# A change to a kernel

A Trainium2 kernel in raw Bass for eight cores. Each change is traced through the code before it is run; then its result is given, and at the end why.

## The inputs

From the reference program:

~~~python
kernel_name = 'mk_conv_seq_d2_conv_nchw512_66f062'
~~~

The reference program's inputs, by name, type and shape, before any split over the cores:

~~~text
x: float32 [8, 512, 32, 32]
L0_conv_gn_w: float32 [512]
L0_conv_gn_b: float32 [512]
L0_conv_qkv_w: float32 [1536, 512]
L0_conv_qkv_b: float32 [1536]
L0_conv_proj_w: float32 [512, 512]
L0_conv_proj_b: float32 [512]
L1_conv_w_qkv: float32 [512, 1536]
L1_conv_b_qkv: float32 [1536]
L1_conv_w_proj: float32 [512, 512]
L1_conv_b_proj: float32 [512]
~~~

## The kernel

This version passes the check below. Parts that the changes do not touch are left out, as marked.

~~~python
from contextlib import ExitStack
import concourse.bass as bass
from concourse import mybir
F32 = mybir.dt.float32
F32R = mybir.dt.float32r
ALU = mybir.AluOpType
ACT = mybir.ActivationFunctionType
AX_X = mybir.AxisListType.X
P = 128
LAYERS = 2
HEADS = 8
PAIRS = HEADS // 2
BANK = 512
GROUPS = 32
EPS = 1e-6
HI, LO = 0, 1
# ... lines 17 to 56 stand in the diff
        order = [key for key in EARLY[:1]]
        if layer > 0:
            order.append((layer - 1, LAST_SUM))
# ... lines 60 to 66 stand in the diff
            banks[layer, ("pv", g)] = 1
            for keys in zip(*groups_of(g)):
                for key in keys[0] + keys[1]:
                    banks[layer, key] = 0
    for n, key in enumerate([LAST_SUM] + LAST_PROJ):
        banks[LAYERS - 1, key] = n % 2
    return banks
def build(nc, x, w, b, gn, pb, y):
    C, T = x.shape
    KC = C // P
    D = C // HEADS
    SCALE = float(D) ** -0.5
    HALF = T // 2
    NC8 = T // P
    assert D == 64 and KC == 4 and PAIRS == 4 and HALF == BANK and NC8 == BLOCKS
    with ExitStack() as ctx:
        def sb(name, shape, dt=F32):
            return ctx.enter_context(nc.sbuf_tensor(name, shape, dt))
        def sem(name):
            return ctx.enter_context(nc.semaphore(name))
        xs = sb("xs", [P, 2, KC, T], F32R)
        acc = sb("acc", [P, KC, T])
        wt = {n: sb(f"w_{n}", [P, 2, KC, P], F32R) for n in "qk"}
        wv = sb("w_v", [P, 2, KC, 2 * P], F32R)
        wo = [sb(f"w_o{i}", [P, 2, KC, P], F32R) for i in range(2)]
        stage = [sb(f"w_stage{i}", [P, KC, P]) for i in range(2)]
        qs = sb("q_heads", [P, 2, 2, T], F32R)
        ks = sb("k_heads", [P, 2, 2, T], F32R)
        vst = sb("v_pixels", [P, PAIRS, NC8, P])
        pt = sb("probs_t", [P, PT_BUFS, 2, BANK])
# ... lines 97 to 102 stand in the diff
        o_lo = sb("o_lo", [P, BANK], F32R)
        ident = sb("ident", [P, P])
        ident_r = sb("ident_r", [P, P], F32R)
        averager = sb("averager", [P, P])
        ones = sb("ones", [P, D])
        sixty = sb("sixty_fourths", [P, P], F32R)
        bias = sb("bias", [P, LAYERS * PAIRS, 3])
        gnw = sb("gnw", [P, KC])
        gnb = sb("gnb", [P, KC])
        oscale = sb("oscale", [P, LAYERS])
        obias = sb("obias", [P, LAYERS, KC])
        stats = sb("stats", [P, KC, 2, 6])
        moments = sb("moments", [P, KC, 2])
        gmean = sb("gmean", [P, KC])
        cvar = sb("cvar", [P, KC])
        rstd = sb("rstd", [P, KC])
        power = sb("power", [P, KC])
        coef_a = sb("coef_a", [P, KC])
        coef_b = sb("coef_b", [P, KC])
        half_max = sb("half_max", [P, 2, 4, 2])
        row_max = sb("row_max", [P, 4, P], F32R)
        ps_s = [ctx.enter_context(nc.psum_tensor(f"ps_scores{i}", [P, 2, BANK], F32)) for i in range(2)]
        ps_x = ctx.enter_context(nc.psum_tensor("ps_maxima", [P, 2, BANK], F32))
        ps_m = [ctx.enter_context(nc.psum_tensor(f"ps_small{i}", [P, BANK], F32)) for i in range(2)]
        scores_ready = sem("scores_ready")
        exp_done = sem("exp_done")
        pv_done = sem("pv_done")
        summed = sem("summed")
        max_ready = sem("max_ready")
        max_free = sem("max_free")
        row_max_ready = sem("row_max_ready")
        small_free = [sem(f"small_free{i}") for i in range(2)]
        to_act = sem("to_act")
# ... lines 136 to 141 stand in the diff
        w_first = [sem(f"w_first{n}") for n in range(4)]
        stage_ready = [sem(f"stage_ready{i}") for i in range(2)]
        stage_used = [sem(f"stage_used{i}") for i in range(2)]
        w_hi = sem("w_hi")
        w_ready = {n: sem(f"w_ready_{n}") for n in "qkvo"}
        acc_ready = [sem(f"acc_ready{c}") for c in range(KC)]
        acc_done = sem("acc_done")
        out_ready = sem("out_ready")
        stored = sem("stored")
        dve_own = sem("dve_own")
        act_own = sem("act_own")
        m_ready = sem("m_ready")
        moments_ready = sem("moments_ready")
        var_ready = sem("var_ready")
        rstd_ready = sem("rstd_ready")
        coef_ready = sem("coef_ready")
        x_ready = [sem(f"x_ready{n}") for n in range(2)]
        x_hi = [sem(f"x_hi{n}") for n in range(2)]
        x_split = [[sem(f"x_split{half}_{n}") for n in range(2)] for half in range(2)]
        params = sem("params")
        const_ready = sem("const_ready")
        pool_own = sem("pool_own")
        bank = group_banks()
        table = [groups_of(g) for g in range(ROUNDS)]
        KINDS = "qkvo"
        halves = [slice(0, HALF), slice(HALF, T)]
        FIRST_W = [("k", 0), ("q", 0), ("v", 0), ("v", 1)]
        raw = pt[:, 0:KC].rearrange("p c h q -> p c (h q)")
        def late(c):
            return c // (KC // 2)
        def first_w(n):
            return sums[:].rearrange("p n h q -> p (n h q)")[:, n * BANK:(n + 1) * BANK].rearrange("p (k m) -> p k m", k=KC)
        def w_tile(kind, pair, part):
            if kind == "v":
                return wv[:, part, :, pair % 2 * P:(pair % 2 + 1) * P]
            return wo[pair % 2][:, part] if kind == "o" else wt[kind][:, part]
        def passes(layer):
            used = [found for found in WEIGHTS if found[1] < PAIRS or layer + 1 < LAYERS]
            return [(len(WEIGHTS) * layer + n, *found) for n, found in enumerate(used)]
        every_pass = [(n, kind, layer * PAIRS + pair) for layer in range(LAYERS) for n, kind, pair, _ in passes(layer)]
        def additions(layer, g, c):
            return (layer * ROUNDS + g) * (BLOCKS - 1) + max(c, 1)
        block = ctx.enter_context(nc.Block())
        @block.sync
        def _(sp):
# ... lines 187 to 189 left out
            for n, (kind, pair) in enumerate(FIRST_W):
                sp.dma_start(first_w(n).rearrange("p k m -> p (k m)"), w[pair, :, KINDS.index(kind), :]).then_inc(w_first[n], 16)
# ... lines 192 to 195 left out
            for n, kind, g in every_pass:
                if n >= 2:
                    sp.wait_ge(stage_used[n % 2], 1).then_inc(stage_used[n % 2], -1)
                sp.dma_start(stage[n % 2][:].rearrange("p k m -> p (k m)"), w[g, :, KINDS.index(kind), :]).then_inc(stage_ready[n % 2], 16)
# ... lines 200 to 204 left out
        @block.tensor
        def _(pe):
            holder = {}
            def start_small(layer, key):
                n = bank[layer, key]
                pe.wait_ge(small_free[n], 1).then_inc(small_free[n], -1)
                holder[n] = (layer, key)
                return ps_m[n]
# ... lines 213 to 219 stand in the diff
                    pe.wait_ge(w_ready[kind], 1).then_inc(w_ready[kind], -1)
                out = start_small(layer, key)
                terms = [(wl, xl, k) for k in K_ORDER for wl, xl in ((HI, HI), (HI, LO), (LO, HI))]
                for n, (wl, xl, k) in enumerate(terms):
# ... lines 224 to 229 stand in the diff
                if n == 0:
                    pe.wait_ge(w_ready["v"], 2).then_inc(w_ready["v"], -2)
                out = start_small(layer, key)
                terms = [(wl, xl, k) for k in K_ORDER for wl, xl in ((HI, HI), (LO, HI), (HI, LO))]
                for i in range(2):
                    pixels = slice((2 * n + i) * P, (2 * n + i + 1) * P)
# ... lines 236 to 242 stand in the diff
                key_half, qb = divmod(tile, 4)
                if tile == 0:
                    emptied(layer, ("q", p, half))
                if tile % 4 == 0 and half == 0:
                    emptied(layer, ("k", p, key_half))
                queries = slice(half * HALF + qb * P, half * HALF + (qb + 1) * P)
                pe.wait_ge(max_free, 1).then_inc(max_free, -1)
                for h in range(2):
# ... lines 251 to 268 stand in the diff
                for n, (stationary, moving) in enumerate(terms):
                    for h in range(2):
                        rows = slice(h * D, (h + 1) * D)
# ... lines 272 to 283 stand in the diff
                pe.wait_ge(summed, additions(layer, g, NC8 - 1))
# ... lines 285 to 291 stand in the diff
                if half == 0 and part == 0:
                    pe.wait_ge(w_ready["o"], 1).then_inc(w_ready["o"], -1)
                if part == 0:
                    pe.wait_ge(o_split, 1).then_inc(o_split, -1)
                out = start_small(layer, key)
                for n, (wl, o) in enumerate(((HI, o_hi), (HI, o_lo), (LO, o_hi))):
                    last = nc.tensor.matmul(out[:], wo[p % 2][:, wl, part, :], o[:], start=n == 0, stop=n == 2)
                last.then_inc(to_dve, 1)
            def group_mean(key):
                pe.wait_ge(moments_ready, 1).then_inc(moments_ready, -1)
                n = bank[key]
                pe.wait_ge(small_free[n], 1).then_inc(small_free[n], -1)
                nc.tensor.matmul(ps_m[n][:, 0:2 * KC], averager[:], moments[:].rearrange("p c s -> p (c s)"), start=True, stop=True).then_inc(to_dve, 1)
            def group_var(key):
                pe.wait_ge(moments_ready, 1).then_inc(moments_ready, -1)
                n = bank[key]
                pe.wait_ge(small_free[n], 1).then_inc(small_free[n], -1)
                nc.tensor.matmul(ps_m[n][:, 0:KC], averager[:], cvar[:], start=True, stop=True).then_inc(to_dve, 1)
            def run(layer, key):
                if key[0] in "qk":
# ... lines 312 to 319 stand in the diff
                    project_out(layer, key)
            pe.wait_ge(const_ready, 1)
            group_mean(("norm", "mean"))
            group_var(("norm", "var"))
            for layer in range(LAYERS):
                run(layer, EARLY[0])
                if layer > 0:
                    run(layer - 1, LAST_SUM)
                run(layer, EARLY[1])
                if layer > 0:
# ... lines 330 to 357 stand in the diff
        @block.scalar
        def _(act):
            def own(instruction):
                instruction.then_inc(act_own, 1)
                act.wait_ge(act_own, 1).then_inc(act_own, -1)
# ... lines 363 to 375 stand in the diff
                nc.scalar.activation((qs if kind == "q" else ks)[:, pair % 2, HI, halves[half]], ps_m[bank[layer, key]][:], ACT.Identity,
                                     bias=bias_at(layer, pair, "qk".index(kind))).then_inc(hi_out, 1)
            def keep_v(layer, key):
                _, two, i = key
                n = bank[layer, key]
# ... lines 381 to 395 stand in the diff
            def round_o(layer, g):
                act.wait_ge(o_divided, 1).then_inc(o_divided, -1)
                nc.scalar.activation(o_hi[:], o_sum[:], ACT.Identity, bias=bias_at(layer, g // 2, 2)).then_inc(o_hi_out, 1)
            def take(layer, key):
                if key[0] in "qk":
# ... lines 401 to 410 stand in the diff
                                     scale=oscale[:, layer:layer + 1]).then_inc(out_ready if layer + 1 == LAYERS else x_ready[late(c)], 1)
            def normalise(half, c):
                nc.scalar.activation(raw[:, c, halves[half]], acc[:, c, halves[half]], ACT.Identity, bias=coef_b[:, c:c + 1], scale=coef_a[:, c:c + 1]).then_inc(x_ready[late(c)], 1)
            def round_w(kind, pair, source):
                nc.scalar.activation(w_tile(kind, pair, HI), source, ACT.Copy).then_inc(w_hi, 1)
            for n, (kind, pair) in enumerate(FIRST_W):
                act.wait_ge(w_first[n], 16)
                round_w(kind, pair, first_w(n))
            act.wait_ge(coef_ready, 1)
# ... lines 420 to 451 stand in the diff
        @block.vector
        def _(dve):
# ... lines 454 to 460 stand in the diff
                if tile == 7:
                    dve.wait_ge(max_free, 1)
                    nc.vector.tensor_tensor(row_max[:].rearrange("p q (h d) -> p (q h) d", d=D), half_max[:, 0].rearrange("p q h -> p (q h)").unsqueeze(2).to_broadcast([P, 8, D]),
                                            half_max[:, 1].rearrange("p q h -> p (q h)").unsqueeze(2).to_broadcast([P, 8, D]), ALU.max).then_inc(row_max_ready, 1)
            def rest_qk(layer, key):
                kind, pair, half = key
                n = bank[layer, key]
                part = (qs if kind == "q" else ks)[:, pair % 2]
# ... lines 469 to 480 stand in the diff
                nc.vector.scalar_tensor_tensor(out=o_lo[:], in0=o_sum[:], scalar=bias[:, layer * PAIRS + g // 2, 2:3], in1=o_hi[:].bitcast(F32),
                                               op0=ALU.add, op1=ALU.subtract).then_inc(o_split, 1)
            def add_projection(layer, key):
                _, g, part = key
                half = g % 2
                n = bank[layer, key]
                dve.wait_ge(to_dve, 1).then_inc(to_dve, -1)
                add = nc.vector.tensor_tensor(acc[:, part, halves[half]], ps_m[n][:], acc[:, part, halves[half]], ALU.add)
                if g < ROUNDS - 2:
                    add.then_inc(small_free[n], 1)
                else:
                    own(add)
                    dve.sem_inc(small_free[n], 1)
                    dve.sem_inc(acc_done, 1)
# ... lines 495 to 502 stand in the diff
                c, half = n // 2, n % 2
                nc.vector.bn_stats(stats[:, c, half, :], acc[:, c, half * HALF:(half + 1) * HALF]).then_inc(dve_own, 1)
            def channel_moments():
                dve.wait_ge(dve_own, 2 * KC).then_inc(dve_own, -2 * KC)
                for c in range(KC):
                    last = nc.vector.bn_aggr(moments[:, c, :], stats[:, c])
                last.then_inc(moments_ready, 1)
            def last_step():
                dve.wait_ge(dve_own, 1).then_inc(dve_own, -1)
            def group_mean():
                dve.wait_ge(to_dve, 1).then_inc(to_dve, -1)
                n = bank[("norm", "mean")]
                own(nc.vector.tensor_copy(gmean[:], ps_m[n][:, 0:2 * KC].rearrange("p (c s) -> p c s", s=2)[:, :, 0]))
                dve.sem_inc(small_free[n], 1)
            def deviation():
                nc.vector.tensor_tensor(cvar[:], moments[:, :, 0], gmean[:], ALU.subtract).then_inc(dve_own, 1)
            def deviation_squared():
                last_step()
                nc.vector.tensor_tensor(cvar[:], cvar[:], cvar[:], ALU.mult).then_inc(dve_own, 1)
            def channel_variance():
                last_step()
                nc.vector.tensor_tensor(cvar[:], cvar[:], moments[:, :, 1], ALU.add).then_inc(moments_ready, 1)
            def group_variance():
                dve.wait_ge(to_dve, 1).then_inc(to_dve, -1)
                n = bank[("norm", "var")]
                own(nc.vector.tensor_scalar(rstd[:], ps_m[n][:, 0:KC], EPS, None, ALU.add))
                dve.sem_inc(small_free[n], 1)
                dve.sem_inc(var_ready, 1)
            def coefficients():
                dve.wait_ge(rstd_ready, 1)
                nc.vector.tensor_tensor(coef_a[:], rstd[:], gnw[:], ALU.mult).then_inc(dve_own, 1)
                last_step()
                nc.vector.tensor_tensor(coef_b[:], gmean[:], coef_a[:], ALU.mult).then_inc(dve_own, 1)
                last_step()
                nc.vector.tensor_tensor(coef_b[:], gnb[:], coef_b[:], ALU.subtract).then_inc(coef_ready, 1)
            def split_first(half, c):
                nc.vector.tensor_scalar(xs[:, HI, c, halves[half]], acc[:, c, halves[half]], coef_a[:, c:c + 1], coef_b[:, c:c + 1],
                                        ALU.mult, ALU.add).then_inc(x_hi[late(c)], 1)
            def split_hi(half, c):
                dve.wait_ge(x_ready[late(c)], 1).then_inc(x_ready[late(c)], -1)
                nc.vector.tensor_copy(xs[:, HI, c, halves[half]], acc[:, c, halves[half]]).then_inc(x_hi[late(c)], 1)
# ... lines 544 to 548 left out
            own(nc.vector.memset(oscale[:, 1:2], 1.0))
            for n in range(2):
                dve.sem_inc(small_free[n], 1)
            dve.sem_inc(max_free, 1)
            dve.wait_ge(const_ready, 1)
            nc.vector.tensor_copy(ident_r[:], ident[:])
            nc.vector.tensor_scalar(sixty[:], averager[:], 0.0, 1.0 / D, ALU.mult, ALU.add)
# ... lines 556 to 567 left out
            own(nc.vector.tensor_scalar(obias[:, 0, :], obias[:, 0, :], oscale[:, 0:1], None, ALU.mult))
            for half in range(2):
                for c in range(KC):
                    split_first(half, c)
                    if late(c):
# ... lines 573 to 583 stand in the diff
                        add_projection(layer - 1, key)
                    for c in range(KC):
                        split_hi(1, c)
# ... lines 587 to 620 stand in the diff
        def _(pool):
            def own(instruction):
# ... lines 623 to 634 stand in the diff
            def rest_w(kind, pair, source):
                pool.wait_ge(w_hi, 1).then_inc(w_hi, -1)
                own(nc.gpsimd.tensor_tensor(w_tile(kind, pair, LO), source, w_tile(kind, pair, HI).bitcast(F32), ALU.subtract))
                pool.sem_inc(w_ready[kind], 1)
# ... lines 639 to 642 left out
            own(nc.gpsimd.memset(ident[:], 0.0))
            own(nc.gpsimd.affine_select(out=ident[:], in_=ident[:], compare_op=ALU.not_equal, fill=1.0, base=0,
                                        pattern=[[-1, P]], channel_multiplier=1))
            own(nc.gpsimd.memset(averager[:], 1.0 / per_group))
            by_group = averager[:].rearrange("p (g m) -> p g m", m=per_group)
            own(nc.gpsimd.affine_select(out=by_group, in_=by_group, compare_op=ALU.is_ge, fill=0.0, base=0,
# ... lines 649 to 651 left out
            own(nc.gpsimd.memset(power[:], -0.5))
            for n, (kind, pair) in enumerate(FIRST_W):
                rest_w(kind, pair, first_w(n))
            inverse_root()
            for half in range(2):
# ... lines 657 to 671 stand in the diff
                            rest_x(half, c, acc)
def kernel(x, L0_conv_gn_w, L0_conv_gn_b, L0_conv_qkv_w, L0_conv_qkv_b, L0_conv_proj_w, L0_conv_proj_b,
           L1_conv_w_qkv, L1_conv_b_qkv, L1_conv_w_proj, L1_conv_b_proj):
    import numpy as np
    import concourse.bacc as bacc
    from concourse.bass_utils import run_bass_kernel_spmd
    B, C, H, W = x.shape
# ... lines 679 to 697 left out
    aps = [nc.dram_tensor(n, a.shape, mybir.dt.from_np(a.dtype), kind="ExternalInput").ap() for n, a in cores[0].items()]
    y = nc.dram_tensor("y", (C, H * W), F32, kind="ExternalOutput").ap()
# ... lines 700 to 702 left out
~~~

## The check

Each version is built for the chip and then run in the instruction-level simulator with its race detector on. The run must end, and the outputs must be finite and agree with the reference within bounds. A version can fail by a data race, a semaphore race, a deadlock, NaN or inf, wrong values, a read of memory that it has not written, or a refusal by the build. The simulator fills memory that was never written with NaN and refuses most reads of bytes that still belong to an earlier tile.

## Change 1, to the kernel above

~~~diff
--- before.py
+++ after.py
@@ -17,40 +17,44 @@
 K_ORDER = (0, 2, 1, 3)
 ROUNDS = 2 * PAIRS
 BLOCKS = 8
-STEPS = ROUNDS * BLOCKS
+STEPS = 4
 PT_BUFS = 6
-MAXIMA = [(0,), (1, 2), (3,), (4, 5), (6, 7), (), (), ()]
+TILES = 8
+def tiles_of(g, step):
+    if step < STEPS - 1:
+        found = [(g + 1, 2 * step + 2), (g + 1, 2 * step + 3)]
+    else:
+        found = [(g + 2, 0), (g + 2, 1)]
+    return [tile for tile in found if tile[0] < ROUNDS]
 def groups_of(g):
     p, half = divmod(g, 2)
-    before, after = [[] for _ in range(BLOCKS)], [[] for _ in range(BLOCKS)]
+    before, after = [[] for _ in range(STEPS)], [[] for _ in range(STEPS)]
     if g > 0:
-        before[2].append(("sum", g - 1))
-    if g + 1 < ROUNDS:
-        before[6].append(("m", g + 1))
-        if g > 0:
+        after[0].append(("sum", g - 1))
+        if g + 1 < ROUNDS:
             for part in range(4):
-                after[4 + part].append(("proj", g - 1, part))
-        if half == 0 and p + 1 < PAIRS:
-            before[1].append(("k", p + 1, 0))
-            before[3].append(("k", p + 1, 1))
-            before[5].append(("q", p + 1, 0))
-        if half == 1:
-            before[1].append(("q", p + 1, 1))
-        if g in (1, 3):
-            for n in range(2):
-                before[3 + 2 * n].append(("v", 1, g - 1 + n))
-    else:
-        after[3].append(("proj", g - 1, 0))
-        before[4].append(("proj", g - 1, 1))
-        after[4].append(("proj", g - 1, 2))
-        before[5].append(("proj", g - 1, 3))
+                (after if part % 2 else before)[2 + part // 2].append(("proj", g - 1, part))
+        else:
+            before[2].append(("proj", g - 1, 0))
+            after[2] += [("proj", g - 1, 1), ("proj", g - 1, 2)]
+            before[3].append(("proj", g - 1, 3))
+    if half == 0 and p + 1 < PAIRS:
+        before[0].append(("k", p + 1, 0))
+        before[1].append(("k", p + 1, 1))
+        after[1].append(("q", p + 1, 0))
+    if half == 1 and p + 1 < PAIRS:
+        before[0].append(("q", p + 1, 1))
+    if g in (1, 3):
+        before[1].append(("v", 1, g - 1))
+        after[1].append(("v", 1, g))
     return before, after
 EARLY = [("k", 0, 0), ("q", 0, 0)]
-FRONT = [("v", 0, 0, 0), 1, ("v", 0, 1, 2), 3, ("k", 0, 1), ("v", 0, 2, 4), 5, ("v", 0, 3, 6), 7, ("q", 0, 1), ("m", 0)]
+FRONT = [(("v", 0, 0), (0, 0)), (("v", 0, 1), (0, 1)), (0, 2), (("k", 0, 1), (0, 3)), (("v", 0, 2), (0, 4)), (0, 5), (("q", 0, 1), (0, 6)), (0, 7),
+         (("v", 0, 3), (1, 0)), (("m", 0), None), (1, 1)]
 LAST_SUM = ("sum", ROUNDS - 1)
 LAST_PROJ = [("proj", ROUNDS - 1, part) for part in range(4)]
-WEIGHTS = [("k", 1, 0), ("q", 1, 2), ("v", 2, 4), ("v", 3, 6), ("o", 0, 9), ("k", 2, 13), ("q", 2, 15), ("o", 1, 22),
-           ("k", 3, 25), ("q", 3, 27), ("o", 2, 35), ("v", 4, 38), ("v", 5, 40), ("k", 4, 42), ("q", 4, 46), ("o", 3, 50)]
+WEIGHTS = [("k", 1, -1), ("q", 1, 1), ("v", 2, 3), ("v", 3, 5), ("o", 0, 9), ("k", 2, 11), ("q", 2, 13), ("o", 1, 22),
+           ("k", 3, 25), ("q", 3, 27), ("o", 2, 34), ("v", 4, 38), ("v", 5, 40), ("k", 4, 42), ("q", 4, 46), ("o", 3, 50)]
 def group_banks():
     banks = {("norm", "mean"): 0, ("norm", "var"): 1}
     for layer in range(LAYERS):
@@ -60,7 +64,7 @@
         order += EARLY[1:]
         if layer > 0:
             order += [(layer - 1, key) for key in LAST_PROJ]
-        order += [key[:3] for key in FRONT if not isinstance(key, int)]
+        order += [key[0] for key in FRONT if isinstance(key[0], tuple)]
         for n, key in enumerate(order):
             banks[key if isinstance(key[1], tuple) else (layer, key)] = n % 2
         for g in range(ROUNDS):
@@ -97,6 +101,7 @@
         sums = sb("sums", [P, 2, 2, BANK])
         m_rows = sb("m_rows", [P, 2, BANK], F32R)
         o_raw = sb("o_raw", [P, BANK])
+        o_norm = sb("o_norm", [P, BANK])
         o_inv = sb("o_inv", [P, BANK])
         o_sum = sb("o_sum", [P, BANK])
         o_hi = sb("o_hi", [P, BANK], F32R)
@@ -136,6 +141,7 @@
         to_dve = sem("to_dve")
         hi_out = sem("hi_out")
         o_out = sem("o_out")
+        o_norm_out = sem("o_norm_out")
         o_divided = sem("o_divided")
         o_hi_out = sem("o_hi_out")
         o_split = sem("o_split")
@@ -213,7 +219,7 @@
             def emptied(layer, key):
                 if holder[bank[layer, key]] == (layer, key):
                     pe.wait_ge(small_free[bank[layer, key]], 1)
-            def project_qk(layer, key):
+            def project_qk(layer, key, tile=None):
                 kind, pair, half = key
                 fresh = kind == "k" and pair == 0
                 if half == 0:
@@ -224,6 +230,8 @@
                     if fresh and n % 3 == 0:
                         pe.wait_ge(x_split[half][late(k)], 1).then_inc(x_split[half][late(k)], -1)
                     last = nc.tensor.matmul(out[:], wt[kind][:, wl, k, :], xs[:, xl, k, halves[half]], start=n == 0, stop=n == len(terms) - 1)
+                    if n == 5 and tile is not None:
+                        rough_scores(layer, *tile)
                 last.then_inc(to_act, 1)
             def project_v(layer, key, tile=None):
                 _, two, n = key
@@ -236,7 +244,7 @@
                     for m, (wl, xl, k) in enumerate(terms):
                         last = nc.tensor.matmul(out[:, i * 256:(i + 1) * 256], xs[:, xl, k, pixels], wv[:, wl, k, :], start=m == 0, stop=m == len(terms) - 1)
                     if i == 0 and tile is not None:
-                        rough_scores(layer, 0, tile)
+                        rough_scores(layer, *tile)
                 last.then_inc(to_act, 1)
             def rough_scores(layer, g, tile):
                 p, half = divmod(g, 2)
@@ -251,18 +259,22 @@
                     rows = slice(h * D, (h + 1) * D)
                     last = nc.tensor.matmul(ps_x[:, h, :], qs[rows, p % 2, HI, queries], ks[rows, p % 2, HI, halves[key_half]], start=True, stop=True)
                 last.then_inc(max_ready, 1)
-            def spread_maxima(layer, key):
+            def spread_maxima(layer, g):
                 pe.wait_ge(row_max_ready, 1).then_inc(row_max_ready, -1)
-                out = start_small(layer, key)
+                out = start_small(layer, ("m", 0)) if g == 0 else ps_x[:, 0, :]
+                if g > 0:
+                    pe.wait_ge(max_free, 1).then_inc(max_free, -1)
                 for qb in range(4):
                     last = nc.tensor.matmul(out[:, qb * P:(qb + 1) * P], row_max[:, qb], ident_r[:], start=True, stop=True)
                 last.then_inc(to_act, 1)
             def scores(layer, g, c):
                 p, half = divmod(g, 2)
-                step = g * BLOCKS + c
+                at = g * BLOCKS + c
                 if c == 0:
                     pe.wait_ge(m_ready, 1).then_inc(m_ready, -1)
-                out = ps_s[step % 2]
+                out = ps_s[at % 2]
+                if layer + at > 1:
+                    pe.wait_ge(exp_done, layer * ROUNDS * BLOCKS + at - 1)
                 keys = slice(c * P, (c + 1) * P)
                 terms = ((sixty, m_rows[:, g % 2, :]), (ks[:, p % 2, HI, keys], qs[:, p % 2, HI, halves[half]]),
                          (ks[:, p % 2, LO, keys], qs[:, p % 2, HI, halves[half]]), (ks[:, p % 2, HI, keys], qs[:, p % 2, LO, halves[half]]))
@@ -272,12 +284,12 @@
                         last = nc.tensor.matmul(out[:, h, :], stationary[rows], moving[rows], start=n == 0, stop=n == len(terms) - 1)
                 last.then_inc(scores_ready, 1)
             def attend(layer, g, c):
-                step = g * BLOCKS + c
-                pe.wait_ge(exp_done, layer * STEPS + step + 1)
+                at = g * BLOCKS + c
+                pe.wait_ge(exp_done, layer * ROUNDS * BLOCKS + at + 1)
                 if c == 0:
                     start_small(layer, ("pv", g))
                 for h in range(2):
-                    last = nc.tensor.matmul(ps_m[1][h * D:(h + 1) * D, :], vst[:, g // 2, c, h * D:(h + 1) * D], pt[:, step % PT_BUFS, h, :], start=c == 0, stop=c == NC8 - 1)
+                    last = nc.tensor.matmul(ps_m[1][h * D:(h + 1) * D, :], vst[:, g // 2, c, h * D:(h + 1) * D], pt[:, at % PT_BUFS, h, :], start=c == 0, stop=c == NC8 - 1)
                 last.then_inc(pv_done, 1)
             def denominators(layer, key):
                 _, g = key
@@ -285,7 +297,7 @@
                 out = start_small(layer, key)
                 for h in range(2):
                     last = nc.tensor.matmul(out[h * D:(h + 1) * D, :], ones[:], sums[:, g % 2, h, :], start=True, stop=True)
-                last.then_inc(to_dve, 1)
+                last.then_inc(to_act, 1)
             def project_out(layer, key):
                 _, g, part = key
                 p, half = divmod(g, 2)
@@ -312,8 +324,6 @@
                     project_qk(layer, key)
                 elif key[0] == "v":
                     project_v(layer, key)
-                elif key[0] == "m":
-                    spread_maxima(layer, key)
                 elif key[0] == "sum":
                     denominators(layer, key)
                 else:
@@ -330,28 +340,35 @@
                     for key in LAST_PROJ:
                         run(layer - 1, key)
                 for key in FRONT:
-                    if isinstance(key, int):
-                        rough_scores(layer, 0, key)
-                    elif key[0] == "v":
-                        project_v(layer, key[:3], key[3])
+                    if isinstance(key[0], int):
+                        rough_scores(layer, *key)
+                    elif key[0][0] == "v":
+                        project_v(layer, *key)
+                    elif key[0][0] == "m":
+                        spread_maxima(layer, 0)
                     else:
-                        run(layer, key)
+                        project_qk(layer, *key)
                 for g in range(ROUNDS):
                     before, after = table[g]
-                    for c in range(BLOCKS):
-                        tiles = MAXIMA[c] if g + 1 < ROUNDS else ()
-                        scores(layer, g, c)
+                    for step in range(STEPS):
+                        tiles = tiles_of(g, step)
+                        if step == STEPS - 1 and g + 1 < ROUNDS:
+                            spread_maxima(layer, g + 1)
+                        for key in before[step]:
+                            run(layer, key)
                         for tile in tiles[:1]:
-                            rough_scores(layer, g + 1, tile)
-                        for key in before[c]:
+                            rough_scores(layer, *tile)
+                        scores(layer, g, 2 * step)
+                        scores(layer, g, 2 * step + 1)
+                        for tile in tiles[1:]:
+                            rough_scores(layer, *tile)
+                        for key in after[step]:
                             run(layer, key)
-                        if (g, c) != (0, 0):
-                            attend(layer, *divmod(g * BLOCKS + c - 1, BLOCKS))
-                        for tile in tiles[1:]:
-                            rough_scores(layer, g + 1, tile)
-                        for key in after[c]:
-                            run(layer, key)
-                attend(layer, ROUNDS - 1, BLOCKS - 1)
+                        if (g, step) != (0, 0):
+                            for n in range(2):
+                                attend(layer, *divmod(g * BLOCKS + 2 * step - 2 + n, BLOCKS))
+                for n in range(2):
+                    attend(layer, ROUNDS - 1, BLOCKS - 2 + n)
             run(LAYERS - 1, LAST_SUM)
             for key in LAST_PROJ:
                 run(LAYERS - 1, key)
@@ -363,13 +380,13 @@
             def bias_at(layer, pair, j):
                 return bias[:, layer * PAIRS + pair, j:j + 1]
             def exps(layer, g, c):
-                step = g * BLOCKS + c
+                at = g * BLOCKS + c
                 act.wait_ge(scores_ready, 1).then_inc(scores_ready, -1)
-                earlier = layer * STEPS + step - PT_BUFS
+                earlier = layer * ROUNDS * BLOCKS + at - PT_BUFS
                 if earlier >= 0:
                     act.wait_ge(pv_done, earlier + 1)
                     act.wait_ge(summed, additions(0, *divmod(earlier, BLOCKS)))
-                nc.scalar.activation(pt[:, step % PT_BUFS], ps_s[step % 2][:], ACT.Exp, scale=SCALE).then_inc(exp_done, 1)
+                nc.scalar.activation(pt[:, at % PT_BUFS], ps_s[at % 2][:], ACT.Exp, scale=SCALE).then_inc(exp_done, 1)
             def round_qk(layer, key):
                 kind, pair, half = key
                 act.wait_ge(to_act, 1).then_inc(to_act, -1)
@@ -381,15 +398,23 @@
                 act.wait_ge(to_act, 1).then_inc(to_act, -1)
                 nc.scalar.activation(vst[:, 2 * two:2 * two + 2, 2 * i:2 * i + 2, :].rearrange("p r c m -> p c r m"),
                                      ps_m[n][:].rearrange("p (c r m) -> p c r m", c=2, r=2), ACT.Copy).then_inc(small_free[n], 1)
-            def keep_maxima(layer, key):
-                _, g = key
+            def keep_maxima(layer, g):
+                act.wait_ge(to_act, 1).then_inc(to_act, -1)
+                if g == 0:
+                    own(nc.scalar.activation(m_rows[:, g % 2, :], ps_m[bank[layer, ("m", 0)]][:], ACT.Copy, scale=-1.0))
+                    act.sem_inc(small_free[bank[layer, ("m", 0)]], 1)
+                else:
+                    own(nc.scalar.activation(m_rows[:, g % 2, :], ps_x[:, 0, :], ACT.Copy, scale=-1.0))
+                    act.sem_inc(max_free, 1)
+                act.sem_inc(m_ready, 1)
+            def keep_denominators(layer, key):
                 n = bank[layer, key]
                 act.wait_ge(to_act, 1).then_inc(to_act, -1)
-                own(nc.scalar.activation(m_rows[:, g % 2, :], ps_m[n][:], ACT.Copy, scale=-1.0))
+                own(nc.scalar.activation(o_norm[:], ps_m[n][:], ACT.Copy))
                 act.sem_inc(small_free[n], 1)
-                act.sem_inc(m_ready, 1)
+                act.sem_inc(o_norm_out, 1)
             def keep_o(layer, g):
-                act.wait_ge(pv_done, layer * STEPS + (g + 1) * BLOCKS)
+                act.wait_ge(pv_done, (layer * ROUNDS + g + 1) * BLOCKS)
                 own(nc.scalar.activation(o_raw[:], ps_m[1][:], ACT.Copy))
                 act.sem_inc(small_free[1], 1)
                 act.sem_inc(o_out, 1)
@@ -401,10 +426,8 @@
                     round_qk(layer, key)
                 elif key[0] == "v":
                     keep_v(layer, key)
-                elif key[0] == "m":
-                    keep_maxima(layer, key)
                 elif key[0] == "sum":
-                    round_o(layer, key[1])
+                    keep_denominators(layer, key)
             def finish(layer, half, c):
                 act.wait_ge(acc_done, 1).then_inc(acc_done, -1)
                 nc.scalar.activation(acc[:, c, halves[half]], acc[:, c, halves[half]], ACT.Identity, bias=obias[:, layer, c:c + 1],
@@ -420,32 +443,49 @@
             for half in range(2):
                 for c in range(KC // 2):
                     normalise(half, c)
+            def pass_weights(layer, block):
+                for n, kind, pair, at in passes(layer):
+                    if at == block:
+                        act.wait_ge(stage_ready[n % 2], 16).then_inc(stage_ready[n % 2], -16)
+                        round_w(kind, pair, stage[n % 2][:])
             for layer in range(LAYERS):
                 take(layer, EARLY[0])
                 if layer > 0:
+                    take(layer - 1, LAST_SUM)
                     round_o(layer - 1, ROUNDS - 1)
                 take(layer, EARLY[1])
                 if layer > 0:
                     for c in range(KC):
                         finish(layer - 1, 1, c)
                 for key in FRONT:
-                    if not isinstance(key, int):
-                        take(layer, key[:3])
+                    if isinstance(key[0], tuple) and key[0][0] == "m":
+                        keep_maxima(layer, 0)
+                    elif isinstance(key[0], tuple):
+                        take(layer, key[0])
+                    if key[0] == ("k", 0, 1):
+                        pass_weights(layer, -1)
                 for g in range(ROUNDS):
                     before, after = table[g]
-                    for c in range(BLOCKS):
-                        exps(layer, g, c)
-                        for key in before[c]:
+                    for step in range(STEPS):
+                        if step == STEPS - 1 and g + 1 < ROUNDS:
+                            keep_maxima(layer, g + 1)
+                        for key in before[step]:
                             take(layer, key)
-                        if c == 0 and g > 0:
+                        exps(layer, g, 2 * step)
+                        exps(layer, g, 2 * step + 1)
+                        for key in after[step]:
+                            take(layer, key)
+                        if g > 0 and step == 0:
                             keep_o(layer, g - 1)
-                        for n, kind, pair, at in passes(layer):
-                            if at == g * BLOCKS + c:
-                                act.wait_ge(stage_ready[n % 2], 16).then_inc(stage_ready[n % 2], -16)
-                                round_w(kind, pair, stage[n % 2][:])
-                        if g + 1 == ROUNDS and c >= 4:
-                            finish(layer, 0, c - 4)
+                        if g > 0 and step == 1:
+                            round_o(layer, g - 1)
+                        pass_weights(layer, g * BLOCKS + 2 * step)
+                        pass_weights(layer, g * BLOCKS + 2 * step + 1)
+                        if g + 1 == ROUNDS and step >= 2:
+                            for c in range(2):
+                                finish(layer, 0, 2 * (step - 2) + c)
                 keep_o(layer, ROUNDS - 1)
+            take(LAYERS - 1, LAST_SUM)
             round_o(LAYERS - 1, ROUNDS - 1)
             for c in range(KC):
                 finish(LAYERS - 1, 1, c)
@@ -454,7 +494,7 @@
             def own(instruction):
                 instruction.then_inc(dve_own, 1)
                 dve.wait_ge(dve_own, 1).then_inc(dve_own, -1)
-            def maxima(tile):
+            def maxima(g, tile):
                 key_half, qb = divmod(tile, 4)
                 dve.wait_ge(max_ready, 1).then_inc(max_ready, -1)
                 nc.vector.tensor_reduce(half_max[:, key_half, qb, :], ps_x[:], AX_X, ALU.max).then_inc(max_free, 1)
@@ -469,12 +509,14 @@
                 dve.wait_ge(hi_out, 1).then_inc(hi_out, -1)
                 nc.vector.scalar_tensor_tensor(out=part[:, LO, halves[half]], in0=ps_m[n][:], scalar=bias[:, layer * PAIRS + pair, "qk".index(kind):"qk".index(kind) + 1],
                                                in1=part[:, HI, halves[half]].bitcast(F32), op0=ALU.add, op1=ALU.subtract).then_inc(small_free[n], 1)
-            def divide(layer, key):
-                n = bank[layer, key]
+            def invert(quarter):
+                if quarter == 0:
+                    dve.wait_ge(o_norm_out, 1).then_inc(o_norm_out, -1)
+                some = slice(quarter * P, (quarter + 1) * P)
+                nc.vector.reciprocal(o_inv[:, some], o_norm[:, some]).then_inc(dve_own, 1)
+            def divide():
+                dve.wait_ge(dve_own, 4).then_inc(dve_own, -4)
                 dve.wait_ge(o_out, 1).then_inc(o_out, -1)
-                dve.wait_ge(to_dve, 1).then_inc(to_dve, -1)
-                own(nc.vector.reciprocal(o_inv[:], ps_m[n][:]))
-                dve.sem_inc(small_free[n], 1)
                 nc.vector.tensor_tensor(o_sum[:], o_raw[:], o_inv[:], ALU.mult).then_inc(o_divided, 1)
             def rest_o(layer, g):
                 dve.wait_ge(o_hi_out, 1).then_inc(o_hi_out, -1)
@@ -495,8 +537,6 @@
             def take(layer, key):
                 if key[0] in "qk":
                     rest_qk(layer, key)
-                elif key[0] == "sum":
-                    divide(layer, key)
                 elif key[0] == "proj":
                     add_projection(layer, key)
             def channel_stats(n):
@@ -573,11 +613,15 @@
                         nc.vector.tensor_scalar(raw[:, c, halves[half]], acc[:, c, halves[half]], coef_a[:, c:c + 1], coef_b[:, c:c + 1], ALU.mult, ALU.add).then_inc(x_ready[1], 1)
                         dve.wait_ge(x_ready[1], 1).then_inc(x_ready[1], -1)
                         rest_x(half, c, raw)
+            def last_o(layer):
+                for quarter in range(4):
+                    invert(quarter)
+                divide()
+                rest_o(layer, ROUNDS - 1)
             for layer in range(LAYERS):
                 take(layer, EARLY[0])
                 if layer > 0:
-                    divide(layer - 1, LAST_SUM)
-                    rest_o(layer - 1, ROUNDS - 1)
+                    last_o(layer - 1)
                 take(layer, EARLY[1])
                 if layer > 0:
                     for key in LAST_PROJ:
@@ -587,34 +631,38 @@
                     for c in range(KC // 2, KC):
                         rest_x(1, c, acc)
                 for key in FRONT:
-                    if isinstance(key, int):
-                        maxima(key)
-                    elif key[0] == "v":
-                        maxima(key[3])
+                    if isinstance(key[0], int):
+                        maxima(*key)
                     else:
-                        take(layer, key)
+                        if key[1] is not None:
+                            maxima(*key[1])
+                        take(layer, key[0])
                 for g in range(ROUNDS):
                     before, after = table[g]
-                    for c in range(BLOCKS):
-                        tiles = MAXIMA[c] if g + 1 < ROUNDS else ()
+                    for step in range(STEPS):
+                        tiles = tiles_of(g, step)
                         for tile in tiles[:1]:
-                            maxima(tile)
-                        if c == 3 and g > 0:
-                            rest_o(layer, g - 1)
-                        for key in before[c]:
+                            maxima(*tile)
+                        if g > 0 and step == 1:
+                            invert(3)
+                            divide()
+                        for key in before[step]:
                             take(layer, key)
                         for tile in tiles[1:]:
-                            maxima(tile)
-                        for key in after[c]:
+                            maxima(*tile)
+                        if g > 0 and step == 0:
+                            for quarter in range(3):
+                                invert(quarter)
+                        if g > 0 and step == 1:
+                            rest_o(layer, g - 1)
+                        for key in after[step]:
                             take(layer, key)
-                        if g + 1 == ROUNDS and layer + 1 < LAYERS and c in (6, 7):
-                            for n in range(2):
-                                split_hi(0, 2 * (c - 6) + n)
                 if layer + 1 < LAYERS:
+                    for c in range(KC):
+                        split_hi(0, c)
                     for c in range(KC // 2, KC):
                         rest_x(0, c, acc)
-            divide(LAYERS - 1, LAST_SUM)
-            rest_o(LAYERS - 1, ROUNDS - 1)
+            last_o(LAYERS - 1)
             for key in LAST_PROJ:
                 add_projection(LAYERS - 1, key)
         @block.gpsimd
@@ -623,12 +671,12 @@
                 instruction.then_inc(pool_own, 1)
                 pool.wait_ge(pool_own, 1).then_inc(pool_own, -1)
             def add_up(layer, g, c):
-                step = g * BLOCKS + c
-                pool.wait_ge(exp_done, layer * STEPS + step + 1)
+                at = g * BLOCKS + c
+                pool.wait_ge(exp_done, layer * ROUNDS * BLOCKS + at + 1)
                 if c > 1:
                     pool.wait_ge(summed, additions(layer, g, c - 1))
-                first = pt[:, (step - 1) % PT_BUFS] if c == 1 else sums[:, g % 2]
-                nc.gpsimd.tensor_tensor(sums[:, g % 2], first, pt[:, step % PT_BUFS], ALU.add).then_inc(summed, 1)
+                first = pt[:, (at - 1) % PT_BUFS] if c == 1 else sums[:, g % 2]
+                nc.gpsimd.tensor_tensor(sums[:, g % 2], first, pt[:, at % PT_BUFS], ALU.add).then_inc(summed, 1)
             def rest_x(half, c, source):
                 pool.wait_ge(x_hi[0], 1).then_inc(x_hi[0], -1)
                 nc.gpsimd.tensor_tensor(xs[:, LO, c, halves[half]], source[:, c, halves[half]], xs[:, HI, c, halves[half]].bitcast(F32), ALU.subtract).then_inc(x_split[half][0], 1)
@@ -657,15 +705,18 @@
                 for c in range(KC // 2):
                     pool.wait_ge(x_ready[0], 1).then_inc(x_ready[0], -1)
                     rest_x(half, c, raw)
+            def pass_weights(layer, block):
+                for n, kind, pair, at in passes(layer):
+                    if at == block:
+                        rest_w(kind, pair, stage[n % 2][:])
+                        pool.sem_inc(stage_used[n % 2], 1)
             for layer in range(LAYERS):
+                pass_weights(layer, -1)
                 for g in range(ROUNDS):
                     for c in range(BLOCKS):
                         if c > 0:
                             add_up(layer, g, c)
-                        for n, kind, pair, at in passes(layer):
-                            if at == g * BLOCKS + c:
-                                rest_w(kind, pair, stage[n % 2][:])
-                                pool.sem_inc(stage_used[n % 2], 1)
+                        pass_weights(layer, g * BLOCKS + c)
                 if layer + 1 < LAYERS:
                     for half in range(2):
                         for c in range(KC // 2):
~~~

### Trace

1. Hunks in order.
- Constants: `STEPS = 4` pairs of blocks per group; `tiles_of` replaces `MAXIMA`; `groups_of` re-times the sum, proj, k, q and v keys; `FRONT` pairs each key but `("m", 0)` with a `(g, tile)`; `WEIGHTS` gets new positions, one of them -1.
- `group_banks`: takes `key[0]` of `FRONT`.
- New SBUF `o_norm`, new semaphore `o_norm_out`.
- PE: `project_qk` and `project_v` can embed a rough tile; `spread_maxima` for g > 0 writes `ps_x[:, 0, :]` under `max_free`; `scores` gains an `exp_done` wait; `denominators` now signals `to_act`; loops go by pairs.
- ACT: `keep_maxima`, `keep_denominators`, `pass_weights`; `round_o` and `finish` are re-timed.
- DVE: `maxima(g, tile)`; `invert` in quarters on `dve_own`, then `divide`; `last_o`; `split_hi(0, c)` moves behind the group loop.
- Pool: renames, plus `pass_weights(layer, -1)`.

2. Score banks. `out = ps_s[at % 2]` is followed by `pe.wait_ge(exp_done, layer * ROUNDS * BLOCKS + at - 1)`. At at = 2 it waits for 1, the exp of block 0, which read bank 0. At at = 35 it waits for 34, the exp of block 33. At at = 63 it waits for 62, the exp of block 61. Layer 0, at 0 and 1, need nothing. Layer 1, at 0, skips the wait because 1 + 0 is not above 1, but the last `attend` of layer 0 waited for 64. Closed by that wait.

3. Probability buffers. `exps` at block 6 waits for `pv_done` 1 and `summed` 1. PE attends blocks 0 and 1 in step 1 after scores 2 and 3, and blocks 4 and 5 in step 3. At block 63 `earlier` is 57, attended in the step whose scores are 58 and 59, ahead of scores 62. The last two attends stand after the loop. No cycle; closed.

4. Denominators. At g ≥ 1, step 0, PE runs `("sum", g - 1)` on bank 0 and increments `to_act`. ACT's `after[0]` holds the same key behind the two exps, so the order matches. ACT copies PSUM to `o_norm`, waits for itself in `own`, then does `act.sem_inc(o_norm_out, 1)`. DVE's `invert(0)` waits for that token before the first read. Both operands of the reciprocal lie in SBUF as F32, which is legal.

5. Could other increments of `dve_own` mix with the four of `invert`? In step 0 quarters 0 to 2 raise it to 3. Then `after[0]` holds only the sum key, on which DVE's `take` does nothing. Step 1 runs `maxima(g + 1, 4)`, which touches `max_ready` and `max_free` only, then `invert(3)`, giving 4, and `divide` takes 4. The `own` in `add_projection` first comes at step 2 of group 7, later. In `last_o` the four quarters and `divide` are adjacent. Closed by `dve.wait_ge(dve_own, 4).then_inc(dve_own, -4)`.

6. Order on bank 0 in step 1 of group 2. PE: k(2,1), rough (3,4), two scores, rough (3,5), q(2,0). DVE: maxima 4, invert, divide, rest of k(2,1), maxima 5, `rest_o(1)`, rest of q(2,0). ACT: k, exps, q, then `round_o(1)`. `rest_o` needs `round_o`, which needs PE's q matmuls, which need the bank freed by DVE's k rest; that stands ahead of `rest_o`. `divide` needs `o_out`, from `keep_o(1)` at the end of step 0. No cycle. In step 2 PE runs proj 0, rough 6, scores, rough 7, proj 1, and DVE takes maxima 6, proj 0, maxima 7, proj 1. It flows.

7. `max_free` has one token, set at the start. `rough_scores` takes it: `pe.wait_ge(max_free, 1).then_inc(max_free, -1)`. DVE's `tensor_reduce` returns it with `.then_inc(max_free, 1)`. The printed body of `maxima` has another user: `if tile == 7: dve.wait_ge(max_free, 1)`, after which `row_max` is computed from `half_max`. This second wait does not decrement. It is how DVE learns that its own reduce has finished, and it holds only if PE leaves the token alone until DVE has passed it.

8. Before the change, `FRONT` ran tile 7, then q(0,1), then `("m", 0)`. PE's spread begins with `pe.wait_ge(row_max_ready, 1)`, and that increment lies behind DVE's wait. The next rough tile, g = 1 tile 0, came after the spread, so the next decrement was ordered behind DVE's wait.

9. The steady state after the change. Tile 7 of g + 1 is the second tile of step 2 (2·2 + 3 = 7). The next taker of `max_free` on PE is `spread_maxima(g + 1)` at the top of step 3, which waits `row_max_ready` first and `max_free` second. The tiles (g + 2, 0) and (g + 2, 1) follow. ACT returns the token after reading `ps_x`. For groups 1 to 7 the ordering holds.

10. Does `FRONT` keep it? The new list has `(0, 7)`, then `(("v", 0, 3), (1, 0))`, then `(("m", 0), None)`, then `(1, 1)`. PE after rough (0,7): `project_v(layer, ("v", 0, 3), (1, 0))`. Following its first 12 matmuls, `if i == 0 and tile is not None: rough_scores(layer, *tile)` runs `pe.wait_ge(max_free, 1).then_inc(max_free, -1)`. The `row_max_ready` wait comes only in the next entry, `spread_maxima(layer, 0)`.

11. DVE in the same span: `maxima(0, 7)` waits `max_ready`, issues the reduce (`max_free` goes 0 to 1 on completion), then `dve.wait_ge(max_free, 1)`. As soon as the value is 1, two waits can be met: DVE's, which leaves 1, and PE's, which sets 0. Is there any path from DVE's wait to PE's decrement? The first signal behind DVE's wait is `row_max_ready`, which PE has not consumed yet. `start_small` for v(0,3) waits for bank tokens belonging to earlier keys, and DVE's q(0,1) rest at tile (0, 6) precedes `maxima(0, 7)`. `emptied` at tile 0 waits `small_free`, which DVE does not return after its wait. No path closes it.

12. If PE takes the token first, DVE sees 0. The next increment is the reduce of `maxima(1, 0)`, behind DVE's stalled wait, so DVE stops and PE later stops at `row_max_ready`. If DVE sees 1 first, its wait is met and DVE goes on. The Trainium skill's overview says that engines run in parallel and synchronize only through semaphores, so neither order is given. The decrement is unordered with a wait on the same semaphore, on every schedule and in both layers.

13. Remaining places. `m_rows[:, (g + 1) % 2]` is rewritten at step 3 of g; its last readers were the scores of g - 1, ahead on PE's queue of the spread whose `to_act` ACT waits on. The -1 weights overwrite `wt["k"]` after ACT took k(0,1), whose `to_act` follows its last matmul. `split_hi(0, c)` waits for `x_ready` from `finish`. None of these fails.

14. Forecast: the fault of steps 10 to 12 is met first, in layer 0's front, before any group runs. The race detector should report PE's decrement of `max_free` against DVE's wait. A real hang is the alternative if PE wins in simulated time, but the unordered clear exists whichever engine wins.

Verdict before the run: it fails with a semaphore race (chance of passing: 6 in 100).

### Result

The version failed with a semaphore race.

~~~text
SemaphoreRace: PE (I-326) decrements semaphore 105:max_free from 1 to 0 and is not ordered after DVE (I-4468)'s wait for it >= 1, which this update can make false again: on hardware the wait may pass before that, after it, or never.
~~~

## Trying a fix

Steps 10 to 12 found it: PE (I-326) takes `max_free` from 1 to 0 for tile (1, 0), unordered with DVE (I-4468)'s wait in `maxima`. DVE needs `dve_own` there; waiting for `row_max` too keeps the next reduce from overwriting `half_max` early.

~~~diff
--- before.py
+++ after.py
@@ -498,9 +498,13 @@
                 key_half, qb = divmod(tile, 4)
                 dve.wait_ge(max_ready, 1).then_inc(max_ready, -1)
-                nc.vector.tensor_reduce(half_max[:, key_half, qb, :], ps_x[:], AX_X, ALU.max).then_inc(max_free, 1)
+                reduced = nc.vector.tensor_reduce(half_max[:, key_half, qb, :], ps_x[:], AX_X, ALU.max)
+                if tile < 7:
+                    reduced.then_inc(max_free, 1)
                 if tile == 7:
-                    dve.wait_ge(max_free, 1)
-                    nc.vector.tensor_tensor(row_max[:].rearrange("p q (h d) -> p (q h) d", d=D), half_max[:, 0].rearrange("p q h -> p (q h)").unsqueeze(2).to_broadcast([P, 8, D]),
-                                            half_max[:, 1].rearrange("p q h -> p (q h)").unsqueeze(2).to_broadcast([P, 8, D]), ALU.max).then_inc(row_max_ready, 1)
+                    own(reduced)
+                    dve.sem_inc(max_free, 1)
+                    own(nc.vector.tensor_tensor(row_max[:].rearrange("p q (h d) -> p (q h) d", d=D), half_max[:, 0].rearrange("p q h -> p (q h)").unsqueeze(2).to_broadcast([P, 8, D]),
+                                                half_max[:, 1].rearrange("p q h -> p (q h)").unsqueeze(2).to_broadcast([P, 8, D]), ALU.max))
+                    dve.sem_inc(row_max_ready, 1)
             def rest_qk(layer, key):
                 kind, pair, half = key
~~~

DVE no longer waits on `max_free`, so only PE takes that token. Tile 7 falls in step 2, after `divide` has taken the four counts, or in the front, where `dve_own` is 0, so `own` counts nothing foreign. Both new waits concern DVE's own instructions and cannot form a cycle. The early tile (1, 0) stays inside the v projection. The remaining risk is a second fault in the re-timed groups that the first hid. Chance of passing: 77 in 100.

The patched version passed the check.

By the diff, DVE no longer waits on `max_free`, and the pass shows no further fault of the patched version in the simulator; the patched version was not run on a chip. The patch cures the fault and keeps tile (1, 0) inside `project_v`. It gives up a little freedom on DVE, which now also waits for each `row_max` write. No run tested that second `own` alone; by the code it is what keeps the next reduce from overwriting `half_max` early.

## Why change 1 failed

As far as decrements go, a wait that only looks at a token is safe while every decrement by another engine that could make it false is ordered behind the wait, or ahead of both the wait and the increment that the wait looks for. The message reports a decrement that is not ordered behind the wait, and by the code PE's decrement for tile (1, 0) is not ordered ahead of that increment either.

Before the change the next taker stood behind `("m", 0)`, where PE waits for `row_max_ready`, which DVE raised only after its look at `max_free`. For groups 1 to 7 that order remains; the new `FRONT` lost it.

A chip could be harmed: engines run independently by the Trainium skill's overview, and if PE wins, DVE waits for a token that only its own later reduce returns.

The trace in hindsight. The forecast was right, by the right cause. Step 10 decided it, by placing tile (1, 0) ahead of the `row_max_ready` wait; step 11 found no path from DVE's wait to PE's decrement.

Step 12's "on every schedule and in both layers" goes further than the message, which names one pair of instructions; it holds by the code, which runs the same `FRONT` in both layers. The recounted numbers hold: `exp_done` 1, 34 and 62 for blocks 2, 35 and 63, `earlier` 57 for block 63, and four increments of `dve_own`.

The pass of the patched version agrees with the deadlock checks in steps 3 and 6, in the simulator.

To carry over. When a reordering moves a taker of a token semaphore forward, look for every other engine that waits on that semaphore without decrementing it, and check that something still orders that wait before the new decrement.
